# A change to a kernel

A Trainium2 kernel in raw Bass. Each change is traced through the code before it is run; then its result is given, and at the end why.

## The inputs

From the reference program:

~~~python
kernel_name = 'mk_gnn_preln_d2_gnn_r16_a24de4'
~~~

The reference program's inputs, by name, type and shape:

~~~text
x: float32 [6250, 256]
src: int32 [100000]
dst: int32 [100000]
L0_gnn_W0_self: float32 [256, 256]
L0_gnn_W0_neigh: float32 [256, 256]
L0_gnn_b0: float32 [256]
L0_gnn_W1_self: float32 [256, 256]
L0_gnn_W1_neigh: float32 [256, 256]
L0_gnn_b1: float32 [256]
L0_gnn_W2_self: float32 [256, 256]
L0_gnn_W2_neigh: float32 [256, 256]
L0_gnn_b2: float32 [256]
L1_gnn_Wq: float32 [256, 256]
L1_gnn_bq: float32 [256]
L1_gnn_Wk: float32 [256, 256]
L1_gnn_bk: float32 [256]
L1_gnn_Wv: float32 [256, 256]
L1_gnn_bv: float32 [256]
L1_gnn_Wo: float32 [256, 256]
L1_gnn_bo: float32 [256]
L1_gnn_W1: float32 [256, 512]
L1_gnn_b1: float32 [512]
L1_gnn_W2: float32 [512, 256]
L1_gnn_b2: float32 [256]
L1_gnn_bn1_g: float32 [256]
L1_gnn_bn1_b: float32 [256]
L1_gnn_bn2_g: float32 [256]
L1_gnn_bn2_b: float32 [256]
~~~

## The kernel

This version passes the check below. Parts that the changes do not touch are left out, as marked.

~~~python
from contextlib import ExitStack
import concourse.bass as bass
from concourse import mybir
P = 128
ALU = mybir.AluOpType
ACT = mybir.ActivationFunctionType
AX = mybir.AxisListType
F32 = mybir.dt.float32
BF16 = mybir.dt.bfloat16
I32 = mybir.dt.int32
BIG = 1.0e30
EPS = 1e-5
SLOPE = 0.2
HEADS = 8
BJ = 4
BE = P * BJ
SLOTS = 7
AHEAD = 4
CHUNKS = 14
def gnn_kernel(nc, x, src, dst, sage_w, sage_b, Wq, bq, Wk, bk, Wv, bv, Wo, bo, W1, b1, W2, b2,
               bn1_g, bn1_b, bn2_g, bn2_b, out):
    N, D = x.shape
    E = src.shape[0]
    DF = W1.shape[1]
    C = D // HEADS
    KD, KF = D // P, DF // P
    NT = -(-N // P)
    NP = NT * P
    NL = N - (NT - 1) * P
    NB = -(-E // BE)
    EP = NB * BE
    VS = D + HEADS
    AUX = 2 * HEADS + 1
    CB = NB // CHUNKS
    CE = CB * BE
    CP = CHUNKS * HEADS
    COLS = NB * BJ
    BT = 4
    BN = BT * P
    BATCHES = NT // BT
    GO = 7
    ROUNDS = NB // SLOTS
    assert NB % SLOTS == 0 and NB % CHUNKS == 0 and KD == 2 and CP <= P
    assert NT % GO == 0 and BATCHES % 2 == 0 and NT - BATCHES * BT == 1
    def dram(name, shape, dt=F32):
        return nc.dram_tensor(name, shape, dt, kind="Internal").ap()
# ... lines 47 to 50 left out
    vs_table = dram("vs_table", (NP, VS))
    v_edges = dram("v_edges", (NB, P, BJ * D))
    dst_ext = dram("dst_ext", (1, EP + 2), I32)
    src_ext = dram("src_ext", (1, EP), I32)
    with ExitStack() as ctx:
        def sb(name, shape, dt=F32):
            return ctx.enter_context(nc.sbuf_tensor(name, shape, dt))
        def ps(name, shape):
            return ctx.enter_context(nc.psum_tensor(name, shape, F32))
        def sem(name):
            return ctx.enter_context(nc.semaphore(name))
        hN_words, ring_words = NT * D, SLOTS * BJ * VS
        T = CE + 2
        arena_words = 4 * T + T // 2 + 2 * COLS * HEADS
        arena = sb("arena", [P, arena_words])
        o_late = 2 * T
        h_nodes = arena[:, 0:hN_words].rearrange("p (t d) -> p t d", d=D)
        o_ring = hN_words
        ring = arena[:, o_ring:o_ring + ring_words].rearrange("p (s w) -> p s w", w=VS)
        o_w = o_ring + ring_words
        w_sage = arena[:, o_w:o_w + 3 * 2 * KD * D].rearrange("p (l k d) -> p l k d", l=3, k=2 * KD)
# ... lines 72 to 143 left out
        def col(name, k):
            return cols[:, col_of[name][0] + k:col_of[name][0] + k + 1]
# ... lines 146 to 153 left out
        WALK = 9
        block = ctx.enter_context(nc.Block())
        def wait(eng, semaphore, value):
            if not isinstance(value, int) or value > 0:
                eng.wait_ge(semaphore, value)
        def first_and_rest(eng, n, body):
            body(0)
            with eng.Fori(1, n) as t:
                body(t)
        def pipeline(eng, n, depth, step):
            for t in range(depth):
                step(t)
            with eng.Fori(depth, n) as t:
                step(t)
            for t in range(n, n + depth):
                step(t)
        def there(t):
            return not isinstance(t, int) or 0 <= t < NT
        def apart(eng):
            eng.sem_inc(passed, 1)
# ... lines 174 to 184 left out
        CONSTS = 16 * len(setup_dmas)
# ... lines 186 to 200 left out
        def setup_scalar(act):
            for to, of in setup_dmas:
                act.dma_start(to, of).then_inc(const_in, 16)
        def setup_gpsimd(pool):
# ... lines 205 to 214 left out
            pool.memset(ones_row[:], 1.0).then_inc(consts_made, 1)
            pool.memset(ring[:, :, D:D + 1], 1.0).then_inc(consts_made, 1)
            pool.iota(row_f[0:1, 0:NT + 1], [[P, NT + 1]], 0, 0, allow_small_or_imprecise_dtypes=True).then_inc(consts_made, 1)
            pool.iota(row_f[0:1, NT + 1:], [[1, NB + SLOTS]], -SLOTS, 0, allow_small_or_imprecise_dtypes=True).then_inc(consts_made, 1)
        NCONST = 11
        def setup_vector(dve):
# ... lines 221 to 224 left out
            def link(ins):
                step[0] += 1
                ins.then_inc(walk_made, 1)
                dve.wait_ge(walk_made, step[0])
# ... lines 229 to 237 left out
            NI = NB + SLOTS
# ... lines 239 to 249 left out
        WALKED = WALK + 1
# ... lines 251 to 260 left out
        G = 7
        def norm_x_sync(sp):
            sp.wait_ge(walk_made, WALKED)
            xt = x[0:(NT - 1) * P, :].rearrange("(t p) d -> p t d", p=P)
            for g in range(0, NT - 1, 12):
                sp.dma_start(h_nodes[:, g:g + 12, :], xt[:, g:g + 12, :]).then_inc(ln_loaded, 16)
            sp.wait_ge(pad_zero, 1)
            sp.dma_start(h_nodes[0:NL, NT - 1, :], x[(NT - 1) * P:N, :]).then_inc(ln_loaded, 16)
            sp.wait_ge(ln_loaded, 16 * ((NT - 1) // 12 + 1))
            sp.dma_start(x_pad.rearrange("t p d -> p t d"), h_nodes[:, :, :]).then_inc(x_padded, 16)
        def rstd_and_shift(dve, var_sem, sqrt_sem, fold_sem):
            dve.tensor_scalar(rstd[:], bn2[:, :, 1], EPS, None, ALU.add).then_inc(var_sem, 1)
            dve.wait_ge(sqrt_sem, 1)
            dve.reciprocal(rstd[:], rstd[:]).then_inc(fold_sem, 1)
            dve.wait_ge(fold_sem, 1)
            dve.scalar_tensor_tensor(shift[:], bn2[:, :, 0], -1.0, rstd[:], ALU.mult, ALU.mult).then_inc(fold_sem, 1)
        def norm_x_vector(dve):
            dve.wait_ge(walk_made, WALKED)
            dve.memset(h_nodes[:, NT - 1, :], 0.0).then_inc(pad_zero, 1)
            dve.wait_ge(ln_loaded, 16 * ((NT - 1) // 12 + 1))
            with dve.Fori(0, NT) as t:
                dve.bn_stats(bn6[:, 0, t, :], h_nodes[:, t, :]).then_inc(ln_stats, 1)
            dve.wait_ge(ln_stats, NT)
            for t in range(NT):
                dve.bn_aggr(bn2[:, t, :], bn6[:, 0, t, :]).then_inc(ln_aggr, 1)
            dve.wait_ge(ln_aggr, NT)
            rstd_and_shift(dve, ln_var, ln_sqrt, ln_fold)
        def norm_x_scalar(act):
            act.wait_ge(ln_var, 1)
            act.activation(rstd[:], rstd[:], ACT.Sqrt).then_inc(ln_sqrt, 1)
            act.wait_ge(ln_fold, 2)
            act.wait_ge(x_padded, 16)
            with act.Fori(0, NT) as t:
                act.activation(h_nodes[:, t, :], h_nodes[:, t, :], ACT.Relu,
                               bias=shift[:, bass.ds(t, 1)], scale=rstd[:, bass.ds(t, 1)]).then_inc(ln_done, 1)
                act.wait_ge(ln_done, t + 1)
                act.dma_start(tables[0].rearrange("(t p) d -> t p d", p=P)[t], h_nodes[:, t, :]).then_inc(stored0, 16)
        PAIRS = NB + NT - 1
        TOTAL = dict(staged=ROUNDS + 1, slots_free=AHEAD + NB, rows_ready=NB, onehot_used=BJ * PAIRS,
                     onehot_made=BJ * PAIRS, base_moved=NT, agg_done=NT, deg=2 * NT, mean_made=NT, self_made=NT,
                     turned=NT, lhs_made=NT, out_done=NT, h_made=NT, stored=16 * NT, landed=16 * BJ * ROUNDS)
        W = {n: sem(n) for n in TOTAL if n != "landed"}
        landed = [sem(f"landed{s}") for s in range(SLOTS)]
        x_in = sem("x_in")
        x1_stats = sem("x1_stats")
        def since(name, w, v):
            return v + w * TOTAL[name]
        def gathers(pool, w, table, width, may_fill):
            IR = SLOTS * BJ
            def stage_indices(first, half):
                pool.tensor_copy(idx[:, half, :], src_e[:, bass.ds(first, IR)]).then_inc(W["staged"], 1)
# ... lines 312 to 314 left out
            def rounds(i2):
                for half in range(2):
                    i = i2 * 2 + half
                    pool.wait_ge(W["staged"], since("staged", w, i + 1))
                    for s in range(SLOTS):
                        may_fill(i, s)
                        apart(pool)
                        for j in range(BJ):
                            k = s * BJ + j
                            pool.indirect_dma_start(ring[:, k, 0:width], None, table,
                                                    bass.IndirectOffsetOnAxis(idx[:, half, k:k + 1], 0)).then_inc(landed[s], 16)
                    stage_indices((i + 1) * IR, 1 - half)
            first_and_rest(pool, ROUNDS // 2, rounds)
        def pairs_of(eng, i):
            return eng.value_load(need[0:1, bass.ds(i, 1)], min_val=0, max_val=BJ * (NB + NT + 1))
        def relay(sp, w):
            sp.sem_inc(W["slots_free"], AHEAD)
            with sp.Fori(0, ROUNDS) as i:
                for s in range(SLOTS):
                    sp.wait_ge(W["onehot_used"], since("onehot_used", w, pairs_of(sp, i * SLOTS + s + AHEAD)))
                    sp.sem_inc(W["slots_free"], 1)
                    sp.wait_ge(landed[s], since("landed", w, (i + 1) * (16 * BJ)))
                    sp.sem_inc(W["rows_ready"], 1)
        def span(eng, t):
            b0 = eng.value_load(tile_block[0:1, bass.ds(t, 1)], min_val=0, max_val=NB - 1)
            b1 = eng.value_load(tile_block[0:1, bass.ds(t + 1, 1)], min_val=0, max_val=NB - 1)
            return b0, b1
        def base_and_span(dve, w, t):
            b0, b1 = span(dve, t)
            if w > 0 or not isinstance(t, int) or t > 0:
                dve.wait_ge(W["onehot_made"], since("onehot_made", w, (b0 + t) * BJ))
            dve.tensor_scalar(iota_t[:], iota_n[:], tile_base[:, bass.ds(t, 1)], None, ALU.add).then_inc(W["base_moved"], 1)
            return b0, b1
        def onehots(dve, w, t, b0, b1, behind_first=None):
            dve.wait_ge(W["base_moved"], since("base_moved", min(w, 3), t + 1))
            apart(dve)
            def of_block(b):
                for j in range(BJ):
                    dve.wait_ge(W["onehot_used"], since("onehot_used", w, (b + t) * BJ + j + 1))
                    dve.tensor_scalar(onehot[:, j, :], iota_t[:], dst_e[:, bass.ds(b * BJ + j, 1)], None,
                                      ALU.is_equal).then_inc(W["onehot_made"], 1)
            if behind_first is None:
                with dve.Fori(b0, b1 + 1) as b:
                    of_block(b)
            else:
                of_block(b0)
                behind_first()
                with dve.If(b0 < b1):
                    with dve.Fori(b0 + 1, b1 + 1) as b:
                        of_block(b)
        def sage_gpsimd(pool, l):
            pool.wait_ge(*((stored0, 16 * NT) if l == 0 else (W["stored"], l * TOTAL["stored"])))
            pool.wait_ge(consts_made, NCONST)
            def may_fill(i, s):
                pool.wait_ge(W["slots_free"], since("slots_free", l, i * SLOTS + s + 1))
            gathers(pool, l, tables[l], D, may_fill)
        def sage_sync(sp, l):
            relay(sp, l)
        def sage_tensor(pe, l):
            if l == 0:
                pe.wait_ge(walk_made, WALKED)
                pe.wait_ge(ident_made, 1)
                pe.wait_ge(consts_made, NCONST)
                pe.wait_ge(const_in, CONSTS)
                pe.sem_inc(W["onehot_used"], BJ)
            def sums(t):
                b0, b1 = span(pe, t)
                wait(pe, W["mean_made"], since("mean_made", l, t))
                pe.matmul(agg[:, 0:D + 1], zero_l[:], zero_r[:, 0:D + 1], start=True, stop=False)
                with pe.Fori(b0, b1 + 1) as b:
                    pe.wait_ge(W["rows_ready"], since("rows_ready", l, b + 1))
                    for j in range(BJ):
                        pe.wait_ge(W["onehot_made"], since("onehot_made", l, (b + t) * BJ + j + 1))
                        pe.matmul(agg[:, 0:D + 1], onehot[:, j, :], ring[:, (b % SLOTS) * BJ + j, 0:D + 1],
                                  start=False, stop=False).then_inc(W["onehot_used"], 1)
                pe.matmul(agg[:, 0:D + 1], zero_l[:], zero_r[:, 0:D + 1], start=False, stop=True).then_inc(W["agg_done"], 1)
            def turn(t):
                wait(pe, W["lhs_made"], since("lhs_made", l, t))
                pe.wait_ge(W["self_made"], since("self_made", l, t + 1))
                for k in range(KD):
                    pe.transpose(tp[:, KD + k, :], h_self[:, k * P:(k + 1) * P], ident[:])
                pe.wait_ge(W["mean_made"], since("mean_made", l, t + 1))
                for k in range(KD):
                    last = pe.transpose(tp[:, k, :], mean[:, k * P:(k + 1) * P], ident[:])
                last.then_inc(W["turned"], 1)
            def products(t):
                wait(pe, W["h_made"], since("h_made", l, t))
                pe.matmul(dense[:, 0:D], ones_row[:], b_sage[0:1, l, :], start=True, stop=False)
                pe.wait_ge(W["lhs_made"], since("lhs_made", l, t + 1))
                for k in range(2 * KD):
                    last = pe.matmul(dense[:, 0:D], lhs[:, k, :], w_sage[:, l, k, :], start=False, stop=k == 2 * KD - 1)
                last.then_inc(W["out_done"], 1)
            def step(t):
                sums(t)
                turn(t)
                products(t)
            def last_layer_step(t):
                if there(t):
                    sums(t)
                if there(t - 1):
                    turn(t - 1)
                if there(t - 2):
                    products(t - 2)
                if there(t - 5):
                    turn_normed_tensor(pe, t - 5)
                if there(t - 6):
                    project_tensor(pe, t - 6)
            if l < 2:
                first_and_rest(pe, NT, step)
            else:
                pipeline(pe, NT, 6, last_layer_step)
        def sage_vector(dve, l):
            def means(t):
                dve.wait_ge(W["agg_done"], since("agg_done", l, t + 1))
                dve.tensor_scalar(small[:, 0:1], agg[:, D:D + 1], 1.0, None, ALU.max).then_inc(W["deg"], 1)
                dve.wait_ge(W["deg"], since("deg", l, 2 * t + 1))
                dve.reciprocal(small[:, 1:2], small[:, 0:1]).then_inc(W["deg"], 1)
                dve.wait_ge(W["deg"], since("deg", l, 2 * t + 2))
                wait(dve, W["turned"], since("turned", l, t))
                dve.tensor_scalar(mean[:], agg[:, 0:D], small[:, 1:2], None, ALU.mult).then_inc(W["mean_made"], 1)
            def residual(t):
                dve.wait_ge(x_in, 16 * t + 16)
                dve.wait_ge(W["out_done"], since("out_done", l, t + 1))
                dve.tensor_tensor(h_nodes[:, t, :], dense[:, 0:D], x_tile[:], ALU.add).then_inc(W["h_made"], 1)
                dve.wait_ge(W["h_made"], since("h_made", l, t + 1))
                apart(dve)
                dve.bn_stats(stats6, h_nodes[:, t, :]).then_inc(x1_stats, 1)
                dve.wait_ge(x1_stats, 2 * t + 1)
                apart(dve)
                dve.bn_aggr(mean_var, stats6).then_inc(x1_stats, 1)
                dve.wait_ge(x1_stats, 2 * t + 2)
                dve.tensor_scalar(var_eps, mean_var[:, 1:2], EPS, None, ALU.add).then_inc(Q["var"], 1)
            def step(t):
                onehots(dve, l, t, *base_and_span(dve, l, t))
                means(t)
            def last_layer_step(t):
                def between():
                    if there(t - 4):
                        norm_fold_vector(dve, t - 4)
                    if there(t - 3):
                        residual(t - 3)
                if there(t):
                    onehots(dve, l, t, *base_and_span(dve, l, t), behind_first=between)
                    means(t)
                else:
                    between()
                if there(t - 7):
                    project_vector(dve, t - 7)
            if l < 2:
                first_and_rest(dve, NT, step)
            else:
                pipeline(dve, NT, 7, last_layer_step)
        def sage_scalar(act, l):
            to = (tables[l + 1].rearrange("(t p) d -> t p d", p=P) if l < 2 else x1_dram)
            def own_rows(t):
                wait(act, W["turned"], since("turned", l, t))
                act.activation(h_self[:], h_nodes[:, t, :], ACT.Copy).then_inc(W["self_made"], 1)
            def take_turned(t):
                act.wait_ge(W["turned"], since("turned", l, t + 1))
                wait(act, W["out_done"], since("out_done", l, t))
                act.activation(lhs[:], tp, ACT.Copy).then_inc(W["lhs_made"], 1)
            def store(t):
                act.wait_ge(W["h_made"], since("h_made", l, t + 1))
                act.dma_start(to[t], h_nodes[:, t, :]).then_inc(W["stored"], 16)
            def step(t):
                own_rows(t)
                take_turned(t)
                act.wait_ge(W["out_done"], since("out_done", l, t + 1))
                apart(act)
                act.activation(h_nodes[:, t, :], dense[:, 0:D], ACT.Relu).then_inc(W["h_made"], 1)
                store(t)
            def x_load(t):
                wait(act, W["h_made"], since("h_made", l, t))
                act.dma_start(x_tile[:], x_pad[t]).then_inc(x_in, 16)
            def root_of(t):
                act.wait_ge(Q["var"], t + 1)
                act.activation(root, var_eps, ACT.Sqrt).then_inc(Q["sqrt"], 1)
            def last_layer_step(t):
                if there(t - 1):
                    own_rows(t - 1)
                if there(t - 3):
                    store(t - 3)
                    root_of(t - 3)
                if there(t - 2):
                    x_load(t - 2)
                if there(t - 1):
                    take_turned(t - 1)
                if there(t - 5):
                    take_normed_scalar(act, t - 5)
                if there(t - 4):
                    norm_scalar(act, t - 4)
                if there(t - 7):
                    values_out_scalar(act, t - 7)
            if l < 2:
                first_and_rest(act, NT, step)
            else:
                pipeline(act, NT, 7, last_layer_step)
                act.wait_ge(Q["hln_out"], 16 * NT)
        Q = {n: sem(f"q_{n}") for n in ("var", "sqrt", "fold", "h_made", "turned", "lhs_made", "out_done",
                                        "taken", "step", "s_made", "hln_out", "vs_out")}
        stats6, mean_var, var_eps, root, scale1, shift1 = (
            small[:, a:b] for a, b in ((40, 46), (46, 48), (48, 49), (49, 50), (50, 51), (51, 52)))
        def norm_fold_vector(dve, t):
            dve.wait_ge(Q["sqrt"], t + 1)
            wait(dve, Q["h_made"], t)
            apart(dve)
            dve.reciprocal(scale1, root).then_inc(Q["fold"], 1)
            dve.wait_ge(Q["fold"], 2 * t + 1)
            dve.scalar_tensor_tensor(shift1, mean_var[:, 0:1], -1.0, scale1, ALU.mult, ALU.mult).then_inc(Q["fold"], 1)
            dve.wait_ge(Q["fold"], 2 * t + 2)
            apart(dve)
        def norm_scalar(act, t):
            wait(act, Q["turned"], t)
            wait(act, Q["hln_out"], 16 * t)
            act.wait_ge(Q["fold"], 2 * t + 2)
            apart(act)
            act.activation(hln, h_nodes[:, t, :], ACT.Relu, bias=shift1, scale=scale1).then_inc(Q["h_made"], 1)
            act.wait_ge(Q["h_made"], t + 1)
            act.dma_start(hln_dram[t], hln).then_inc(Q["hln_out"], 16)
        def turn_normed_tensor(pe, t):
            pe.wait_ge(Q["h_made"], t + 1)
            wait(pe, Q["lhs_made"], t)
            for k in range(KD):
                last = pe.transpose(tp_q[:, k, :], hln[:, k * P:(k + 1) * P], ident[:])
            last.then_inc(Q["turned"], 1)
        def project_tensor(pe, t):
            pe.wait_ge(Q["lhs_made"], t + 1)
            wait(pe, Q["taken"], t)
            wait(pe, Q["step"], 4 * t)
            for k in range(KD):
                pe.matmul(qk_ps, lhs_q[:, k, :], w_qkv[:, k, 0:2 * D], start=k == 0, stop=k == KD - 1)
            for k in range(KD):
                last = pe.matmul(dense2[:, 0:D], lhs_q[:, k, :], w_qkv[:, k, 2 * D:3 * D], start=k == 0, stop=k == KD - 1)
            last.then_inc(Q["out_done"], 1)
        def take_normed_scalar(act, t):
            act.wait_ge(Q["turned"], t + 1)
            wait(act, Q["out_done"], t)
            act.activation(lhs_q, tp_q[:, 0:KD, :], ACT.Copy).then_inc(Q["lhs_made"], 1)
        def values_out_scalar(act, t):
            act.wait_ge(Q["taken"], t + 1)
            act.wait_ge(Q["s_made"], t + 1)
            act.dma_start(vs_table.rearrange("(t p) d -> t p d", p=P)[t], vs_tile[:]).then_inc(Q["vs_out"], 16)
        def project_vector(dve, t):
            dve.wait_ge(Q["out_done"], t + 1)
            dve.tensor_tensor(qk[:], qk_ps, b_qkv[:, 0:2 * D], ALU.add).then_inc(Q["step"], 1)
            wait(dve, Q["vs_out"], 16 * t)
            dve.tensor_tensor(vs_tile[:, 0:D], dense2[:, 0:D], b_qkv[:, 2 * D:3 * D], ALU.add).then_inc(Q["taken"], 1)
            dve.wait_ge(Q["step"], t * 4 + 1)
            dve.tensor_tensor(qk[:, 0:D], qk[:, 0:D], qk[:, D:2 * D], ALU.mult).then_inc(Q["step"], 1)
            dve.wait_ge(Q["step"], t * 4 + 2)
            dve.tensor_reduce(small[:, 8:8 + HEADS], qk[:, 0:D].rearrange("p (h c) -> p h c", h=HEADS), AX.X,
                              ALU.add).then_inc(Q["step"], 1)
            dve.wait_ge(Q["step"], t * 4 + 3)
            dve.tensor_scalar(s_node[:, t, :], small[:, 8:8 + HEADS], float(C) ** -0.5, None, ALU.mult).then_inc(Q["step"], 1)
            dve.wait_ge(Q["step"], t * 4 + 4)
            apart(dve)
            dve.tensor_copy(vs_tile[:, D:VS], s_node[:, t, :]).then_inc(Q["s_made"], 1)
        A = {n: sem(f"a_{n}") for n in ("s_taken", "zeroed", "sd_added",
                                        "node_made", "dst_ready")}
        a_stored = [sem(f"a_stored{s}") for s in range(SLOTS)]
        sp_in = [sem(f"sp_in{s}") for s in range(SLOTS)]
        VS_DONE = 16 * NT
        def gather_values_gpsimd(pool):
            pool.wait_ge(Q["vs_out"], VS_DONE)
            def may_fill(i, s):
                wait(pool, a_stored[s], i * 16)
                pool.wait_ge(A["s_taken"], i * SLOTS + s + 1)
            gathers(pool, 3, vs_table, VS, may_fill)
        dst_loaded, scan_step = sem("dst_loaded"), sem("scan_step")
        same, ends = ccol[0:CP, 3:4], (ccol[0:CP, 6:7], ccol[0:CP, 7:8])
        def scan_marks_sync(sp):
            sp.wait_ge(Q["out_done"], NT)
            sp.wait_ge(Q["taken"], NT)
            sp.wait_ge(Q["hln_out"], 16 * NT)
            sp.wait_ge(W["stored"], since("stored", 2, 16 * NT))
            for c in range(CHUNKS):
                sp.dma_start(dst_t[c * HEADS:(c + 1) * HEADS, 0:T],
                             dst_ext[0:1, c * CE:c * CE + T].broadcast_to([HEADS, T])).then_inc(dst_loaded, 16)
            sp.dma_start(dst_i[:].rearrange("p (b j) -> p b j", j=BJ),
                         dst_ext[0:1, 0:EP].rearrange("a (b p j) -> (a p) b j", p=P, j=BJ)).then_inc(dst_loaded, 16)
        def scan_marks_vector(dve):
            def link(step, ins):
                ins.then_inc(scan_step, 1)
                dve.wait_ge(scan_step, step)
            dve.wait_ge(dst_loaded, 16 * (CHUNKS + 1))
            link(1, dve.tensor_tensor(keep_t[:, 0:CE + 1], dst_t[:, 1:T], dst_t[:, 0:T - 1], ALU.is_equal))
            link(2, dve.tensor_scalar(keep_t[:, 0:CE + 1], keep_t[:, 0:CE + 1], -1.0, BIG, ALU.add, ALU.mult))
            link(3, dve.tensor_copy(ends[0], dst_t[:, 1:2]))
            link(4, dve.tensor_copy(ends[1], dst_t[:, CE:CE + 1]))
            link(5, dve.tensor_tensor(same, ends[0], ends[1], ALU.is_equal))
            link(6, dve.tensor_scalar(same, same, -1.0, BIG, ALU.add, ALU.mult))
        def gather_values_sync(sp):
            def one_round(i):
                for s in range(SLOTS):
                    b = i * SLOTS + s
                    sp.wait_ge(W["onehot_used"], since("onehot_used", 3, pairs_of(sp, b)))
                    sp.dma_start(dst_b[:, s, :], dst_ext[0:1, bass.ds(b * BE + 1, BE)].broadcast_to([P, BE])).then_inc(sp_in[s], 16)
                    if s > 0 or not isinstance(i, int):
                        sp.wait_ge(sp_in[s - 1], (i + 1) * 16 if s > 0 else i * 16)
                        sp.sem_inc(A["dst_ready"], 1)
                    sp.wait_ge(landed[s], since("landed", 3, (i + 1) * (16 * BJ)))
                    sp.dma_start(v_edges[b].rearrange("p (j d) -> p j d", d=D),
                                 ring[:, s * BJ:(s + 1) * BJ, 0:D]).then_inc(a_stored[s], 16)
            first_and_rest(sp, ROUNDS, one_round)
            sp.wait_ge(sp_in[SLOTS - 1], ROUNDS * 16)
            sp.sem_inc(A["dst_ready"], 1)
        def gather_values_scalar(act):
            act.sem_inc(A["s_taken"], SLOTS)
            with act.Fori(0, ROUNDS) as i:
                for s in range(SLOTS):
                    act.wait_ge(landed[s], since("landed", 3, (i + 1) * (16 * BJ)))
                    act.activation(s_src[:, bass.ds((i * SLOTS + s) * BJ, BJ), :], ring[:, s * BJ:(s + 1) * BJ, D:VS],
                                   ACT.Copy).then_inc(A["s_taken"], 1)
        def gather_values_vector(dve):
            dve.memset(s_dst[:], 0.0).then_inc(A["zeroed"], 1)
            dve.wait_ge(A["zeroed"], 1)
            dve.sem_inc(A["sd_added"], 1)
            with dve.Fori(0, NT) as t:
                b0, b1 = span(dve, t)
                dve.tensor_copy(small[:, 16:17], node_id[:, bass.ds(t, 1)]).then_inc(A["node_made"], 1)
                dve.wait_ge(A["node_made"], t + 1)
                apart(dve)
                with dve.Fori(b0, b1 + 1) as b:
                    dve.wait_ge(A["dst_ready"], b + 1)
                    for j in range(BJ):
                        dve.wait_ge(W["onehot_used"], since("onehot_used", 3, (b + t) * BJ + j + 1))
                        dve.tensor_scalar(onehot[:, j, :], dst_b[:, b % SLOTS, j:BE:BJ], small[:, 16:17], None,
                                          ALU.is_equal).then_inc(W["onehot_made"], 1)
                    dve.wait_ge(W["onehot_used"], since("onehot_used", 3, (b + t) * BJ + 2 * BJ))
                    at_b = s_dst[:, bass.ds(b * BJ, BJ), :].rearrange("p k h -> p (k h)")
                    dve.tensor_tensor(at_b, at_b, aux_ps[:, 0:BJ * HEADS], ALU.add).then_inc(A["sd_added"], 1)
        def gather_values_tensor(pe):
            pe.wait_ge(Q["step"], 4 * NT)
            with pe.Fori(0, NT) as t:
                b0, b1 = span(pe, t)
                with pe.Fori(b0, b1 + 1) as b:
                    pe.wait_ge(A["sd_added"], b + t + 1)
                    for j in range(BJ):
                        pe.wait_ge(W["onehot_made"], since("onehot_made", 3, (b + t) * BJ + j + 1))
                        pe.matmul(aux_ps[:, j * HEADS:(j + 1) * HEADS], onehot[:, j, :], s_node[:, t, :],
                                  start=True, stop=True, skip_group_check=True).then_inc(W["onehot_used"], 1)
        B = {n: sem(f"b_{n}") for n in ("step", "turned", "taken", "alpha", "scan", "row", "rowps",
                                        "colps", "max_made", "back", "back_taken", "args", "exps", "aux_made")}
        BG = CB
        def turn_bank(g):
            return banks[:, 5 + g % 2, :].rearrange("p (j n) -> p j n", n=P)
        def softmax_tensor(pe):
            pe.wait_ge(B["alpha"], 1)
            for g in range(BG):
                if g >= 2:
                    pe.wait_ge(B["taken"], g - 1)
                for j in range(BJ):
                    last = pe.transpose(turn_bank(g)[0:CP, j, :], alpha_k[:, g * BJ + j, :], ident[:])
                last.then_inc(B["turned"], 1)
            for d in range(2):
                pe.wait_ge(B["scan"], d + 1)
                for k in range(3):
                    last = pe.transpose(aux_ps[0:1, k * CP:(k + 1) * CP], ccol[0:CP, k:k + 1], ident[0:CP, 0:CP])
                last.then_inc(B["rowps"], 1)
                pe.wait_ge(B["row"], d + 1)
                pe.matmul(dense2[0:CP, 0:1], crow[0:1, 5, :], ones_row[0:1, 0:1], start=True, stop=True).then_inc(B["colps"], 1)
            pe.wait_ge(B["max_made"], 1)
            for g in range(BG):
                if g >= 2:
                    pe.wait_ge(B["back_taken"], g - 1)
                for j in range(BJ):
                    last = pe.transpose(turn_bank(g)[:, j, 0:CP], fwd_t[:, g * BE + j:(g + 1) * BE:BJ], ident[0:CP, 0:CP])
                last.then_inc(B["back"], 1)
        def softmax_scalar(act):
            for s in range(SLOTS):
                act.wait_ge(a_stored[s], 16 * ROUNDS)
            for g in range(BG):
                act.wait_ge(B["turned"], g + 1)
                act.activation(alpha_t[:, g * BE:(g + 1) * BE].rearrange("q (p j) -> q p j", j=BJ),
                               turn_bank(g)[0:CP, :, :].rearrange("q j p -> q p j"), ACT.Copy).then_inc(B["taken"], 1)
            for g in range(BG):
                act.wait_ge(B["back"], g + 1)
                to = max_e.rearrange("p (c k) h -> p k c h", c=CHUNKS)[:, g * BJ:(g + 1) * BJ]
                act.activation(to, turn_bank(g)[:, :, 0:CP].rearrange("p j (c h) -> p j c h", h=HEADS), ACT.Copy).then_inc(B["back_taken"], 1)
            act.wait_ge(B["args"], 1)
            act.activation(aux_e[:, :, 0:HEADS], s_src[:], ACT.Exp).then_inc(B["exps"], 1)
            act.wait_ge(B["args"], 2)
            act.activation(aux_e[:, :, HEADS:2 * HEADS], s_dst[:], ACT.Exp).then_inc(B["exps"], 1)
        def softmax_vector(dve):
            steps = [0]
            def link(ins):
                steps[0] += 1
                ins.then_inc(B["step"], 1)
                dve.wait_ge(B["step"], steps[0])
            dve.wait_ge(A["sd_added"], NB + NT)
            dve.wait_ge(A["s_taken"], SLOTS + NB)
            link(dve.tensor_tensor(s_src[:], s_src[:], s_dst[:], ALU.add))
            link(dve.scalar_tensor_tensor(s_src[:], s_src[:], SLOPE, s_src[:], ALU.mult, ALU.max))
            dve.tensor_copy(alpha_k.rearrange("p k (c h) -> p c k h", c=CHUNKS),
                            s_src.rearrange("p (c k) h -> p c k h", c=CHUNKS)).then_inc(B["alpha"], 1)
            link(dve.tensor_tensor(s_dst[:], s_dst[:], s_dst[:], ALU.add))
            link(dve.scalar_tensor_tensor(s_dst[:], s_dst[:], SLOPE, s_dst[:], ALU.mult, ALU.max))
            dve.wait_ge(B["taken"], BG)
            for d in range(2):
                if d == 0:
                    run, flip = fwd_t, slice(None)
                    keep, out_edge, in_edge = keep_t[:, 0:CE], slice(CE - 1, CE), keep_t[:, 0:1]
                else:
                    run, flip = bwd_t, slice(None, None, -1)
                    keep, out_edge, in_edge = keep_t[:, 1:CE + 1], slice(0, 1), keep_t[:, CE:CE + 1]
                link(dve.tensor_tensor_scan(run[:, flip], keep[:, flip], alpha_t[:, flip], -BIG, ALU.add, ALU.max))
                link(dve.tensor_copy(ccol[0:CP, 0:1], run[:, out_edge]))
                link(dve.tensor_copy(ccol[0:CP, 2:3], in_edge))
                dve.tensor_tensor(ccol[0:CP, 1:2], in_edge, same, ALU.add).then_inc(B["scan"], 1)
                dve.wait_ge(B["rowps"], d + 1)
                link(dve.tensor_copy(crow[0:1, 0:3, :].rearrange("a k (h c) -> a k h c", h=HEADS),
                                     aux_ps[0:1, 0:3 * CP].rearrange("a (k c h) -> a k h c", k=3, h=HEADS)))
                link(dve.tensor_tensor_scan(crow[0:1, 3, flip], crow[0:1, 1, flip], crow[0:1, 0, flip], -BIG, ALU.add, ALU.max))
                link(dve.memset(crow[0:1, 4, :], -BIG))
                to, of = (slice(1, CP), slice(0, CP - 1)) if d == 0 else (slice(0, CP - 1), slice(1, CP))
                link(dve.tensor_tensor(crow[0:1, 4, to], crow[0:1, 3, of], crow[0:1, 2, to], ALU.add))
                dve.tensor_copy(crow[0:1, 5, :].rearrange("a (c h) -> a h c", h=HEADS),
                                crow[0:1, 4, :].rearrange("a (h c) -> a h c", h=HEADS)).then_inc(B["row"], 1)
                dve.wait_ge(B["colps"], d + 1)
                link(dve.tensor_copy(ccol[0:CP, 4:5], dense2[0:CP, 0:1]))
                tmp = bwd_t if d == 0 else alpha_t
                link(dve.tensor_scalar(tmp, dst_t[:, 1:CE + 1], ends[d], -BIG, ALU.not_equal, ALU.mult))
                link(dve.scalar_tensor_tensor(run, tmp, ccol[0:CP, 4:5], run, ALU.add, ALU.max))
            dve.tensor_tensor(fwd_t, fwd_t, bwd_t, ALU.max).then_inc(B["max_made"], 1)
            dve.wait_ge(B["back_taken"], BG)
            link(dve.tensor_tensor(max_e[:], max_e[:], s_dst[:], ALU.max))
            dve.tensor_tensor(s_src[:], s_src[:], max_e[:], ALU.subtract).then_inc(B["args"], 1)
            dve.tensor_tensor(s_dst[:], s_dst[:], max_e[:], ALU.subtract).then_inc(B["args"], 1)
            link(dve.tensor_tensor(aux_e[:, :, 2 * HEADS], dst_i[:], dst_e[:], ALU.is_lt))
            dve.wait_ge(B["exps"], 2)
            own = aux_e[:, :, HEADS:2 * HEADS]
            dve.tensor_tensor(own, own, aux_e[:, :, 2 * HEADS:AUX].broadcast_to([P, COLS, HEADS]),
                              ALU.mult).then_inc(B["aux_made"], 1)
        C2 = {n: sem(f"c_{n}") for n in ("aux_there", "rows_ready", "agg_done", "agg_taken", "step", "attn_made", "v_in", "hln_in",
                                         "turned", "lhs_made", "out_done", "h_made", "stats")}
        late_in = sem("late_in")
        def weigh_sync(sp):
            sp.wait_ge(B["exps"], 2)
            for to, of in ((w_o, Wo), (w_1, W1), (w_2, W2)):
                sp.dma_start(to, of.rearrange("(k p) n -> p k n", p=P)).then_inc(late_in, 16)
            with sp.Fori(0, ROUNDS) as i:
                for s in range(SLOTS):
                    b = i * SLOTS + s
                    sp.wait_ge(W["onehot_used"], since("onehot_used", 4, pairs_of(sp, b)))
                    sp.dma_start(v_ring[:, s * BJ:(s + 1) * BJ, 0:D],
                                 v_edges[b].rearrange("p (j d) -> p j d", d=D)).then_inc(sp_in[s], 16)
        def weigh_gpsimd(pool):
            pool.wait_ge(B["aux_made"], 1)
            with pool.Fori(0, ROUNDS) as i:
                for s in range(SLOTS):
                    pool.wait_ge(sp_in[s], (i + 1) * 16 + 16 * ROUNDS)
                    apart(pool)
                    of_b = bass.ds((i * SLOTS + s) * BJ, BJ)
                    pool.tensor_copy(v_ring[:, s * BJ:(s + 1) * BJ, D:D + AUX], aux_e[:, of_b, :]).then_inc(C2["aux_there"], 1)
                    v = v_ring[:, s * BJ:(s + 1) * BJ, 0:D].rearrange("p j (h c) -> p j h c", h=HEADS)
                    w = aux_e[:, of_b, 0:HEADS].rearrange("p j (h o) -> p j h o", o=1)
                    pool.tensor_tensor(v, v, w.broadcast_to([P, BJ, HEADS, C]), ALU.mult).then_inc(C2["rows_ready"], 1)
        def weigh_tensor(pe):
            pe.wait_ge(late_in, 48)
            AW = D + AUX
            def step(t):
                if there(t):
                    b0, b1 = span(pe, t)
                    wait(pe, C2["agg_taken"], t)
                    pe.matmul(agg[:, 0:AW], zero_l[:], zero_r[:, 0:AW], start=True, stop=False)
                    with pe.Fori(b0, b1 + 1) as b:
                        pe.wait_ge(C2["aux_there"], b + 1)
                        apart(pe)
                        pe.wait_ge(C2["rows_ready"], b + 1)
                        for j in range(BJ):
                            pe.wait_ge(W["onehot_made"], since("onehot_made", 4, (b + t) * BJ + j + 1))
                            pe.matmul(agg[:, 0:AW], onehot[:, j, :], v_ring[:, (b % SLOTS) * BJ + j, :],
                                      start=False, stop=False).then_inc(W["onehot_used"], 1)
                    pe.matmul(agg[:, 0:AW], zero_l[:], zero_r[:, 0:AW], start=False, stop=True).then_inc(C2["agg_done"], 1)
                if there(t - 1):
                    pe.wait_ge(C2["attn_made"], t)
                    wait(pe, C2["lhs_made"], t - 1)
                    for k in range(KD):
                        last = pe.transpose(tp[:, k, :], mean[:, k * P:(k + 1) * P], ident[:])
                    last.then_inc(C2["turned"], 1)
                if there(t - 2):
                    pe.wait_ge(C2["lhs_made"], t - 1)
                    wait(pe, C2["h_made"], KD * (t - 2))
# ... lines 798 to 803 left out
                    last.then_inc(C2["out_done"], 1)
            pipeline(pe, NT, 2, step)
        def weigh_vector(dve):
            own, den = small[:, 8:16], small[:, 16:24]
            step = C2["step"]
            STEPS = 5
            def heads(a):
                return a.rearrange("p (h c) -> p h c", h=HEADS)
            def spread(a):
                return a.rearrange("p (h o) -> p h o", o=1).broadcast_to([P, HEADS, C])
# ... lines 814 to 828 left out
            def tile_step(t):
                if there(t):
                    b0, b1 = base_and_span(dve, 4, t)
                    onehots(dve, 4, t, b0, b1, (lambda: attention(t - 1)) if there(t - 1) else (lambda: None))
                elif there(t - 1):
                    attention(t - 1)
                if there(t - 3):
                    dve.wait_ge(C2["h_made"], KD * (t - 2))
                    apart(dve)
                    tile_stats(dve, t - 3, C2["stats"])
            pipeline(dve, NT, 3, tile_step)
        def tile_stats(dve, t, done):
            nodes = NL if isinstance(t, int) and t == NT - 1 else P
            for f in range(KD):
                dve.bn_stats(bn6[:, f, t, :], h_cols[:, t, f, 0:nodes]).then_inc(done, 1)
        def weigh_scalar(act):
            def step(t):
                if there(t):
                    wait(act, C2["attn_made"], t)
                    act.dma_start(x_tile[:], vs_table.rearrange("(t p) d -> t p d", p=P)[t, :, 0:D]).then_inc(C2["v_in"], 16)
                    act.wait_ge(C2["agg_done"], t + 1)
                    act.activation(sums, agg[:, 0:D + AUX], ACT.Copy).then_inc(C2["agg_taken"], 1)
                if there(t - 1):
                    wait(act, C2["out_done"], t - 1)
                    act.dma_start(h_self[:], hln_dram[t - 1]).then_inc(C2["hln_in"], 16)
                    act.wait_ge(C2["turned"], t)
                    act.activation(lhs[:, 0:KD, :], tp[:, 0:KD, :], ACT.Copy).then_inc(C2["lhs_made"], 1)
                if there(t - 2):
                    act.wait_ge(C2["out_done"], t - 1)
                    apart(act)
                    for f in range(KD):
                        act.activation(h_cols[:, t - 2, f, :], dense[:, f * P:(f + 1) * P], ACT.Identity,
                                       bias=col("bo", f)).then_inc(C2["h_made"], 1)
            pipeline(act, NT, 2, step)
        F = {n: sem(f"f_{n}") for n in ("step", "var", "root", "hb_made", "f1_done", "f1_taken", "z_done", "z_made",
                                        "stats2", "x1_in", "zs_made", "turned", "o_made", "o_out")}
        scale, bias, var = (lambda f, i=i: small[:, 32 + 8 * f + i:33 + 8 * f + i] for i in (3, 4, 2))
        FOLD_STEPS = 5 * KD
# ... lines 867 to 883 left out
        def roots(act, w):
            act.wait_ge(F["var"], KD * (w + 1))
            for f in range(KD):
                act.activation(var(f), var(f), ACT.Sqrt).then_inc(F["root"], 1)
        def batch(i, f):
            if isinstance(i, int) and i == BATCHES:
                return h_cols[:, i * BT:NT, f, :]
            return h_cols[:, bass.ds(i * BT, BT), f, :]
        def nodes_of(i):
            return (NT - BATCHES * BT) * P if isinstance(i, int) and i == BATCHES else BN
        def tiles_of(a, i):
            return a[:, 0:nodes_of(i)].rearrange("p (t n) -> p t n", n=P)
# ... lines 896 to 898 left out
            def norm(i):
                for f in range(KD):
                    dve.tensor_scalar(batch(i, f), batch(i, f), scale(f), bias(f), ALU.mult, ALU.add).then_inc(F["hb_made"], 1)
# ... lines 902 to 904 left out
            def residual(i):
                for f in range(KD):
                    dve.wait_ge(F["z_done"], i * KD + f + 1)
                    apart(dve)
                    dve.scalar_tensor_tensor(batch(i, f), tiles_of(banks[:, 4 + f, :], i), col("b2", f), batch(i, f),
                                             ALU.add, ALU.add).then_inc(F["z_made"], 1)
                dve.wait_ge(F["z_made"], (i + 1) * KD)
                apart(dve)
                for t in range(nodes_of(i) // P):
                    tile_stats(dve, i * BT + t, F["stats2"])
# ... lines 915 to 926 left out
        def turned_bank(g):
            return banks[:, g % 2 * 4:g % 2 * 4 + 4, :].rearrange("p k n -> p (k n)")
        def feed_forward_tensor(pe):
            def first(i, half):
                for m in range(KF):
                    wait(pe, F["f1_taken"], KF * (i - 1) + m + 1)
                    for k in range(KD):
                        if m == 0:
                            pe.wait_ge(F["hb_made"], i * KD + k + 1)
                        last = pe.matmul(banks[:, m, 0:nodes_of(i)], w_1[:, k, m * P:(m + 1) * P], batch(i, k),
                                         start=k == 0, stop=k == KD - 1)
                    last.then_inc(F["f1_done"], 1)
            def second(i, half):
                for f in range(KD):
                    wait(pe, F["z_made"], KD * (i - 1) + f + 1)
                    for m in range(KF):
                        if f == 0:
                            pe.wait_ge(F["f1_taken"], i * KF + m + 1)
                        last = pe.matmul(banks[:, 4 + f, 0:nodes_of(i)], w_2[:, m, f * P:(f + 1) * P],
                                         f1[:, half, m, 0:nodes_of(i)], start=m == 0, stop=m == KF - 1)
                    last.then_inc(F["z_done"], 1)
            def two(i2):
                for half in range(2):
                    i = i2 * 2 + half
                    first(i, half)
                    if not (isinstance(i, int) and i == 0):
                        second(i - 1, 1 - half)
# ... lines 954 to 970 left out
            def take(i, half):
                for m in range(KF):
                    act.wait_ge(F["f1_done"], i * KF + m + 1)
                    if m == 0:
                        wait(act, F["z_done"], (i - 1) * KD)
                    act.activation(f1[:, half, m, 0:nodes_of(i)], banks[:, m, 0:nodes_of(i)], ACT.Relu,
                                   bias=col("b1", m)).then_inc(F["f1_taken"], 1)
            def two(i2):
                for half in range(2):
                    take(i2 * 2 + half, half)
# ... lines 981 to 1002 left out
        def _(sp):
            setup_sync(sp)
            norm_x_sync(sp)
            for l in range(3):
                sage_sync(sp, l)
            scan_marks_sync(sp)
            gather_values_sync(sp)
            weigh_sync(sp)
            feed_forward_sync(sp)
        @block.scalar
        def _(act):
            setup_scalar(act)
            norm_x_scalar(act)
            for l in range(3):
                sage_scalar(act, l)
            gather_values_scalar(act)
            softmax_scalar(act)
            weigh_scalar(act)
            feed_forward_scalar(act)
        @block.vector
        def _(dve):
            setup_vector(dve)
            norm_x_vector(dve)
            for l in range(3):
                sage_vector(dve, l)
            scan_marks_vector(dve)
            gather_values_vector(dve)
            softmax_vector(dve)
            weigh_vector(dve)
            feed_forward_vector(dve)
        @block.tensor
        def _(pe):
            for l in range(3):
                sage_tensor(pe, l)
            gather_values_tensor(pe)
            softmax_tensor(pe)
            weigh_tensor(pe)
            feed_forward_tensor(pe)
        @block.gpsimd
        def _(pool):
            setup_gpsimd(pool)
            for l in range(3):
                sage_gpsimd(pool, l)
            gather_values_gpsimd(pool)
            weigh_gpsimd(pool)
_INS = ["x", "src", "dst"] + [f"L0_gnn_{n}" for i in range(3) for n in (f"W{i}_self", f"W{i}_neigh", f"b{i}")] + [
    f"L1_gnn_{n}" for n in ("Wq", "bq", "Wk", "bk", "Wv", "bv", "Wo", "bo", "W1", "b1", "W2", "b2",
                            "bn1_g", "bn1_b", "bn2_g", "bn2_b")]
def kernel(**inputs):
# ... lines 1052 to 1057 left out
    for name in _INS:
        v = _np.ascontiguousarray(inputs[name])
        arrays[f"in_{name}_dram"] = v
        a[name] = nc.dram_tensor(f"in_{name}_dram", v.shape, _mybir.dt.from_np(v.dtype), kind="ExternalInput").ap()
    out = nc.dram_tensor("out_0_dram", inputs["x"].shape, _mybir.dt.float32, kind="ExternalOutput").ap()
# ... lines 1063 to 1069 left out
~~~

## The check

Each version is built for the chip and then run in the instruction-level simulator with its race detector on. The run must end, and the outputs must be finite and agree with the reference within bounds. A version can fail by a data race, a semaphore race, a deadlock, NaN or inf, wrong values, a read of memory that it has not written, or a refusal by the build. The simulator fills memory that was never written with NaN and refuses most reads of bytes that still belong to an earlier tile.

## Change 1, to the kernel above

~~~diff
--- before.py
+++ after.py
@@ -413,16 +413,16 @@
                     sums(t)
                 if there(t - 1):
                     turn(t - 1)
+                if there(t - 4):
+                    turn_normed_tensor(pe, t - 4)
                 if there(t - 2):
                     products(t - 2)
-                if there(t - 5):
-                    turn_normed_tensor(pe, t - 5)
-                if there(t - 6):
-                    project_tensor(pe, t - 6)
+                if there(t - 4):
+                    project_tensor(pe, t - 4)
             if l < 2:
                 first_and_rest(pe, NT, step)
             else:
-                pipeline(pe, NT, 6, last_layer_step)
+                pipeline(pe, NT, 4, last_layer_step)
         def sage_vector(dve, l):
             def means(t):
                 dve.wait_ge(W["agg_done"], since("agg_done", l, t + 1))
@@ -458,12 +458,12 @@
                     means(t)
                 else:
                     between()
-                if there(t - 7):
-                    project_vector(dve, t - 7)
+                if there(t - 5):
+                    project_vector(dve, t - 5)
             if l < 2:
                 first_and_rest(dve, NT, step)
             else:
-                pipeline(dve, NT, 7, last_layer_step)
+                pipeline(dve, NT, 5, last_layer_step)
         def sage_scalar(act, l):
             to = (tables[l + 1].rearrange("(t p) d -> t p d", p=P) if l < 2 else x1_dram)
             def own_rows(t):
@@ -490,8 +490,12 @@
                 act.wait_ge(Q["var"], t + 1)
                 act.activation(root, var_eps, ACT.Sqrt).then_inc(Q["sqrt"], 1)
             def last_layer_step(t):
+                if there(t - 6):
+                    values_out_scalar(act, t - 6)
                 if there(t - 1):
                     own_rows(t - 1)
+                if there(t - 4):
+                    norm_scalar(act, t - 4)
                 if there(t - 3):
                     store(t - 3)
                     root_of(t - 3)
@@ -499,16 +503,12 @@
                     x_load(t - 2)
                 if there(t - 1):
                     take_turned(t - 1)
-                if there(t - 5):
-                    take_normed_scalar(act, t - 5)
                 if there(t - 4):
-                    norm_scalar(act, t - 4)
-                if there(t - 7):
-                    values_out_scalar(act, t - 7)
+                    take_normed_scalar(act, t - 4)
             if l < 2:
                 first_and_rest(act, NT, step)
             else:
-                pipeline(act, NT, 7, last_layer_step)
+                pipeline(act, NT, 6, last_layer_step)
                 act.wait_ge(Q["hln_out"], 16 * NT)
         Q = {n: sem(f"q_{n}") for n in ("var", "sqrt", "fold", "h_made", "turned", "lhs_made", "out_done",
                                         "taken", "step", "s_made", "hln_out", "vs_out")}
@@ -612,9 +612,6 @@
                     if s > 0 or not isinstance(i, int):
                         sp.wait_ge(sp_in[s - 1], (i + 1) * 16 if s > 0 else i * 16)
                         sp.sem_inc(A["dst_ready"], 1)
-                    sp.wait_ge(landed[s], since("landed", 3, (i + 1) * (16 * BJ)))
-                    sp.dma_start(v_edges[b].rearrange("p (j d) -> p j d", d=D),
-                                 ring[:, s * BJ:(s + 1) * BJ, 0:D]).then_inc(a_stored[s], 16)
             first_and_rest(sp, ROUNDS, one_round)
             sp.wait_ge(sp_in[SLOTS - 1], ROUNDS * 16)
             sp.sem_inc(A["dst_ready"], 1)
@@ -625,6 +622,8 @@
                     act.wait_ge(landed[s], since("landed", 3, (i + 1) * (16 * BJ)))
                     act.activation(s_src[:, bass.ds((i * SLOTS + s) * BJ, BJ), :], ring[:, s * BJ:(s + 1) * BJ, D:VS],
                                    ACT.Copy).then_inc(A["s_taken"], 1)
+                    act.dma_start(v_edges[i * SLOTS + s].rearrange("p (j d) -> p j d", d=D),
+                                  ring[:, s * BJ:(s + 1) * BJ, 0:D]).then_inc(a_stored[s], 16)
         def gather_values_vector(dve):
             dve.memset(s_dst[:], 0.0).then_inc(A["zeroed"], 1)
             dve.wait_ge(A["zeroed"], 1)
@@ -681,8 +680,6 @@
                     last = pe.transpose(turn_bank(g)[:, j, 0:CP], fwd_t[:, g * BE + j:(g + 1) * BE:BJ], ident[0:CP, 0:CP])
                 last.then_inc(B["back"], 1)
         def softmax_scalar(act):
-            for s in range(SLOTS):
-                act.wait_ge(a_stored[s], 16 * ROUNDS)
             for g in range(BG):
                 act.wait_ge(B["turned"], g + 1)
                 act.activation(alpha_t[:, g * BE:(g + 1) * BE].rearrange("q (p j) -> q p j", j=BJ),
@@ -703,6 +700,8 @@
                 dve.wait_ge(B["step"], steps[0])
             dve.wait_ge(A["sd_added"], NB + NT)
             dve.wait_ge(A["s_taken"], SLOTS + NB)
+            for s in range(SLOTS):
+                dve.wait_ge(a_stored[s], 16 * ROUNDS)
             link(dve.tensor_tensor(s_src[:], s_src[:], s_dst[:], ALU.add))
             link(dve.scalar_tensor_tensor(s_src[:], s_src[:], SLOPE, s_src[:], ALU.mult, ALU.max))
             dve.tensor_copy(alpha_k.rearrange("p k (c h) -> p c k h", c=CHUNKS),
~~~

### Trace

1. Hunks, in the diff's order.
   - PE `last_layer_step`: `turn_normed_tensor` at lag 4, before `products(t - 2)`; `project_tensor` at lag 4; depth 4. Touches `tp_q`, `qk_ps`, `dense2`.
   - DVE: `project_vector` at lag 5, depth 5. Touches `qk`, `vs_tile`, `s_node`.
   - ACT: `values_out_scalar` at lag 6 goes first, `norm_scalar(t - 4)` before `store`, `take_normed_scalar(t - 4)` last; depth 6.
   - SP `gather_values_sync`: loses the `landed[s]` wait and the `v_edges` store.
   - ACT `gather_values_scalar`: gains that store, incrementing `a_stored[s]`.
   - `softmax_scalar` loses the `a_stored` waits; `softmax_vector` gains them.

2. Pipeline bounds. PE runs t to NT+3, so lag 4 ends at NT-1. DVE runs to NT+4, so lag 5 ends at NT-1. ACT runs to NT+5, so lag 6 ends at NT-1. In the loops, PE starts at t=4 (index 0), DVE at 5, ACT at 6, so no symbolic index is negative. `there` removes the other trips.

3. Does PE's step t hang at `turn_normed_tensor(pe, t - 4)`? It waits Q h_made >= t-3, from `norm_scalar(t-4)` in ACT step t. That stands behind `values_out(t-6)`, which needs `project_vector(t-6)` of DVE step t-1, and `own_rows(t-1)`, which needs W turned t-1 from PE step t-1. It also needs fold 2(t-4)+2 from DVE step t's `between`. That needs Q sqrt t-3 (`root_of(t-4)`, ACT step t-1) and Q h_made t-4 (ACT step t-1). None of these depends on a later part of PE step t.

4. DVE's `between` precedes the remaining onehots that `sums(t)` needs. `residual(t-3)` waits out_done t-2, from `products(t-3)` in PE step t-1, and x_in 16(t-2), from ACT step t-1. Both are behind PE's step t, so `sums(t)` gets its onehots.

5. ACT's tail in step t: `store(t-3)` and `root_of(t-3)` wait for `residual(t-3)`, which DVE reaches in step t. `take_turned(t-1)` waits turned t, which PE increments before `turn_normed`, and out_done t-1, from `products(t-2)`. Does PE reach `products(t-2)`? It needs Q h_made, which ACT made earlier in its step; lhs_made t-1 (ACT step t-1); and h_made t-2 (`residual(t-3)`). Yes. Then `take_normed(t-4)` needs Q turned t-3, already incremented, and Q out_done t-4, from PE step t-1. `project_tensor(t-4)` then finds Q lhs_made t-3. Placing `products` before `project` closes this chain.

6. `project_tensor(t-4)` also waits taken t-4 and step 4(t-4), from `project_vector(t-5)` at the end of DVE step t. DVE first passes `means(t)`, needing agg_done t+1 and turned t, both earlier in PE step t. `project_vector(t-5)` waits out_done t-4 (PE step t-1) and vs_out 16(t-5). The last of those stores is `values_out(t-6)`, first in ACT step t, which needs only DVE step t-1. No cycle. For t=4 on PE the waits are zero; at t=5 `project(1)` waits taken 1 and step 4, from `project_vector(0)` at DVE t=5. On PE's last trip, NT+3, `project(NT-1)` needs `project_vector(NT-2)` at DVE step NT+3, which exists.

7. Are single buffers still guarded with shorter lags?
   - `hln`: `norm_scalar(t)` waits Q turned t and hln_out 16t, covering the transpose's and the DMA's reads.
   - `tp_q`: the next transpose waits Q lhs_made t.
   - `lhs_q`: `take_normed` waits Q out_done t.
   - `qk_ps` and `dense2`: `project` waits taken t and step 4t.
   - `vs_tile`: waits vs_out 16t; its store waits taken and s_made.
   - `scale1`, `shift1`: `norm_fold` waits Q h_made t.
   - `root`: `root_of(t-3)` waits var from `residual(t-3)`, which follows the completed fold of t-4.
   - `h_nodes[t-4]`: `norm_scalar` no longer has its own step's `store` before it, but `store(t-4)` of step t-1 waited h_made t-3.

8. PSUM banks. The allocations are left out. Can the earlier `tp_q` write meet a new reader in its bank? In the old order `turn_normed` could already overlap ACT reading `tp`, DVE reading `agg` and `project_vector` reading `dense2`. The printed order adds a new kind of pair: `turn_normed(t-4)`, now before `products(t-2)`, can overlap `residual(t-3)` reading `dense`, which needs `tp_q` and `dense` in different banks. The Trainium skill's PSUM page makes same bank and quadrant accesses collide whatever the addresses, so this argument is about tensors, not addresses. Ordered pairs on `tp_q` itself are closed in step 7.

9. The moved store. ACT waits `landed[s]` at `16 * BJ` times i+1 past the third base, the full count, so all rows are present. The Trainium skill's DMA page says only the full count means landed; this is met. The store and the activation both only read `ring`. `v_edges[i * SLOTS + s]` uses the same kind of symbolic index as SP's `b`, and ACT issues DMAs elsewhere.

10. Refill: Pool's `may_fill` waits a_stored[s] at i*16 and s_taken at i*SLOTS+s+1. Round 0 waits for neither store; round 1 waits 16, i.e. that slot's one store. One DMA per slot is in flight, so no wait can be met by a mixture. `landed[s]` cannot grow again until the store, issued after ACT's wait, completes.

11. SP without `landed`: it now runs ahead. `dst_b` slot reuse is still held by `pairs_of(sp, b)` on onehot_used, and `sp_in[s-1]` is waited before that slot's next issue; slot 6 is waited at the next round's s=0, and after the loop. `dst_ready` still counts in order. Could slots 1 to 6 of `dst_b` now overwrite something formerly protected by `landed[0]`, which implied all vs_out? The layout is left out. SP has still passed Q out_done NT, taken NT, hln_out and W stored, and slot 0 was always loaded without `landed`. Among late project operands only `qk`, `small`, `s_node` and `vs_tile` outlive these waits; nothing printed places `dst_b` there.

12. The moved waits. `alpha_t` may cover `ring`. `softmax_scalar` writes it after B turned, which PE gives after B alpha, which DVE gives after all seven a_stored waits. So removing ACT's waits leaves the order through DVE and PE. `weigh_sync` reads `v_edges` after B exps 2, which follows B args from DVE, again after a_stored. DVE's writes to `s_src` and `alpha_k` are only later than before. No a_stored increment depends on DVE's softmax, so there is no hang: total 16*ROUNDS per slot.

13. Gather start. Pool waits vs_out 16*NT, all issued by ACT's step NT+5. ACT's gather loop comes after its hln_out wait and makes no demand on SP. The numeric operations are unchanged.

14. Weighing: no cycle, no unguarded reuse and no lost order was found. The riskiest new accesses are the lag-4 chain inside one PE step, closed by `products(t - 2)` standing before `project_tensor(pe, t - 4)`, and ACT's overwrite through `alpha_t`, closed by DVE's a_stored waits. The remaining doubt is the hidden layout of `dst_b` and the banks. The forecast is a pass.

Verdict before the run: it passes the check (chance of passing: 85 in 100).

### Result

The version passed the check.

## Why change 1 passed

A near version failed with a data race:

~~~text
RaceCondition: Single-core race (core 0)
WRITE(arena) without proper synchronization with prior op READ(arena) that updates a_stored0 to 448, but this WRITE only waited on a_stored0 >= 432. The prior op is SDMA packets on HWDGE queue of Activation (qActDynamicHW) engines 0,1,2,3,4,5,6,7,8,9,10,11,12,13,14,15 (#563 on engine 0).
[cut]
~~~

From that version to this one:

~~~diff
--- before.py
+++ after.py
@@ -681,6 +681,4 @@
                 last.then_inc(B["back"], 1)
         def softmax_scalar(act):
-            for s in range(SLOTS):
-                act.wait_ge(a_stored[s], 16 * ROUNDS)
             for g in range(BG):
                 act.wait_ge(B["turned"], g + 1)
@@ -703,4 +701,6 @@
             dve.wait_ge(A["sd_added"], NB + NT)
             dve.wait_ge(A["s_taken"], SLOTS + NB)
+            for s in range(SLOTS):
+                dve.wait_ge(a_stored[s], 16 * ROUNDS)
             link(dve.tensor_tensor(s_src[:], s_src[:], s_dst[:], ALU.add))
             link(dve.scalar_tensor_tensor(s_src[:], s_src[:], SLOPE, s_src[:], ALU.mult, ALU.max))
~~~

The riskiest place is the last round of `v_edges` stores, now issued by ACT. Pool's `may_fill` waits `i * 16`, so in round 27 it shows `a_stored[0]` only at 432. The message's 448 is `16 * ROUNDS` for ROUNDS = 28. `A["s_taken"]` proves that ACT's activations finished, not the store issued after each one.

In the near version ACT waited in `softmax_scalar`, but DVE did not. ACT's waits stand before its own `alpha_t` writes and what follows `B["taken"]`. The DVE copy into `alpha_k` comes earlier. The message names only arena; `alpha_k` is the likely writer, since `s_src` and `s_dst` were already in use while the ring was live. The printed loop `dve.wait_ge(a_stored[s], 16 * ROUNDS)` now stands before it, and `B["alpha"]`, then `B["turned"]`, carry that order to ACT's `alpha_t` writes.

The deciding rule, from the message and the Trainium skill's DMA page, is that the overwriter must be ordered after the store's full completion count, or after later DMA writes on every ring that the store used. The kernel before had no such DVE wait. There, SP's later `dst_b` loads, seen through `sp_in` and `dst_ready`, likely ordered stores 0 to 5 on the same queue; slot 6 is not covered that way, and the layout is left out.

On a chip. No chip run of this version is shown, and a pass in the simulator leaves that open.

The trace in hindsight. The forecast was right. Step 12 decided it: the wait moved to DVE comes before `B["alpha"]`, so the order reaches ACT through PE. It reached the protecting line but named ACT's `alpha_t` as the access at risk; the likely unguarded write in the near version is DVE's earlier `alpha_k` copy, which step 12 called only "later than before". Step 8 rested on left-out bank allocations, and step 11 on the left-out place of `dst_b`. The pass settles both for the simulator only. The chain of steps 3 to 6 ran without deadlock.

To carry over. When a DMA store moves to another engine's queue, find the first engine that overwrites its source and check that this engine's waits, directly or through other engines, reach the last store's full count or later DMA writes on all its rings; a wait on a different engine that no semaphore carries over, or one round short, does not order it by itself.
